# A change to a kernel

A Trainium2 kernel in raw Bass. Each change is traced through the code before it is run; then its result is given, and at the end why.

## The inputs

From the reference program:

~~~python
kernel_name = 'mk_flamingo_gated_d1_seqx_r4_635fb9'
~~~

The reference program's inputs, by name, type and shape:

~~~text
x: float32 [32, 128, 512]
ctx_512: float32 [32, 128, 128]
g_xattn: float32 [1]
g_ffn: float32 [1]
L0_xattn_Wq: float32 [2048, 512]
L0_xattn_w_kc_q: float32 [16, 128, 384]
L0_xattn_w_kc_kv: float32 [16, 128, 128]
L0_xattn_W_qr: float32 [16, 384, 64]
L0_xattn_W_kr: float32 [16, 128, 64]
L0_xattn_Wo: float32 [512, 2048]
L0_ffn_router: float32 [512, 8]
L0_ffn_w_up_gate: float32 [8, 512, 704]
L0_ffn_w_down: float32 [8, 352, 512]
L0_ffn_shared_w_up_gate: float32 [512, 2816]
L0_ffn_shared_w_down: float32 [1408, 512]
~~~

## The kernel

This version passes the check below. Parts that the changes do not touch are left out, as marked.

~~~python
from contextlib import ExitStack
import concourse.bass as bass
from concourse import mybir
F32 = mybir.dt.float32
BF16 = mybir.dt.bfloat16
I32 = mybir.dt.int32
F16 = mybir.dt.float16
ALU = mybir.AluOpType
ACT = mybir.ActivationFunctionType
AX = mybir.AxisListType
P = 128
NB = 32
# ... lines 13 to 15 left out
H = 16
# ... lines 17 to 40 left out
HI, LO = 0, 1
PASSES = ((HI, HI), (HI, LO), (LO, HI))
# ... lines 43 to 50 left out
def build(nc, x, kv_t, kv_n, gates, Wq, w_qk, W_qr, W_kr, w_kv, Wo_t, router, tables, w_shared, w_expert,
          route_const, token_ids, out):
    ctx = ExitStack()
    with ctx:
# ... lines 55 to 87 left out
        M_w = halves(M_region).rearrange("p (l h n) -> p l h n", l=2, h=H)
# ... lines 89 to 178 left out
        after = arena[:, h_rows_at:h_rows_at + 2 * IP + 4 * IP]
# ... lines 180 to 203 left out
        o_bank = [bank("o0"), bank("o1")]
        p_bank = bank("p_bank")
        m_bank = bank("m_bank")
        ab_bank = [score_bank[0], score_bank[1], o_bank[0], o_bank[1]]
        def piece_bank(q):
            return score_bank[1] if q % 2 == 1 and q < 6 else p_bank
        ctx_bank = [c_bank, t_bank]
        acc_bank = [o_bank[0], o_bank[1], t_bank, c_bank]
        gate_bank = [score_bank[0], p_bank]
        up_bank = [score_bank[1], m_bank]
        xd_bank = [o_bank[0], o_bank[1]]
# ... lines 215 to 226 left out
        m_mm, m_hi, m_lo = sem("m_mm"), sem("m_hi"), sem("m_lo")
# ... lines 228 to 242 left out
        lg_mm, lg_up, xn2_hi = sem("lg_mm"), sem("lg_up"), sem("xn2_hi")
# ... lines 244 to 250 left out
        gu_mm, silu_done, h_mul, h_hi, h_lo = sem("gu_mm"), sem("silu_done"), sem("h_mul"), sem("h_hi"), sem("h_lo")
# ... lines 252 to 258 left out
        xg_in = [sem(f"xg_in{i}") for i in range(4)]
        xgT_in = [sem(f"xgT_in{i}") for i in range(4)]
        hxT_in = [sem(f"hxT_in{i}") for i in range(4)]
        turn_begun, pad_zero = sem("turn_begun"), sem("pad_zero")
        xgate_mm, xup_mm, xsilu, xmul, xhh, xhl = (sem("xgate_mm"), sem("xup_mm"), sem("xsilu"), sem("xmul"), sem("xhh"),
                                                   sem("xhl"))
        xd_mm, xo_up = sem("xd_mm"), sem("xo_up")
        xo_out = [sem(f"xo_out{i}") for i in range(4)]
        now_done, r_in = sem("now_done"), sem("r_in")
        w_raw_in = [sem("w_raw_in0"), sem("w_raw_in1")]
        w_summed, seven_hi, seven_lo = sem("w_summed"), sem("seven_hi"), sem("seven_lo")
        x_summed = sem("x_summed")
        product_mm, m1_up, half_done = sem("product_mm"), sem("m1_up"), sem("half_done")
        block = ctx.enter_context(nc.Block())
        def wait(eng, s, c, per, it):
            if it is None:
                if c > 0:
                    eng.wait_ge(s, c)
            else:
                assert c > 0
                eng.wait_ge(s, it * per + c)
        def at(c, per, it):
            return c if it is None else it * per + c
        def run_steps(eng, step, last=LAST_STEP):
            for k in range(-12, LOOP_STEP):
                step(k, None)
            with eng.Fori(0, LOOPS) as it:
                for k in range(LOOP_STEP, LOOP_STEP + BODY):
# ... lines 287 to 296 stand in the diff
            return (gate_bank[1], up_bank[1], gate_bank[0], up_bank[0])[(7 * n + r) % 4][:, 0:HALF]
        def run_shared(step):
            for v in range(22, 89):
                step(v, None)
        def run_experts(eng, step, first=0, last=NS + 3):
            for k in range(first, 6):
                step(k, None)
            with eng.Fori(0, 3) as it:
                for k in range(6, 6 + 2 * TPX):
                    step(k, it)
            for k in range(6 + 6 * TPX, last):
                step(k, None)
        def attention_over(eng):
            for s, c in ((o_mm, NB), (x1_done, NB), (lg_mm, NB), (lg_up, NB), (xn2_ready, NB), (xn2_lo, NB),
                         (ropeN_step, 6 * NG)):
                eng.wait_ge(s, c)
            for p in range(2):
                for s in (x1_out, xn2_out):
                    eng.wait_ge(s[p], 16 * NB // 2)
        @block.sync
        def _(sp):
            def step(k, it):
                m = k % 8
                u = k + 3
                if within(u, NU):
                    wait(sp, share_lo, u + 1, 16, it)
                    if it is not None:
                        sp.sem_inc(turn_begun, 1)
# ... lines 325 to 343 left out
                    g = k // 8 + 2
                    if within(g, NG):
                        for s in range(2):
                            wait(sp, xn1_lo, 2 * g + s + 1, 4, it)
                            if it is not None:
                                sp.sem_inc(turn_begun, 1)
                            sp.dma_start_transpose(
                                xT1[g % 2].rearrange("p l t n -> p (l t) n")[:, :, s * S:(s + 1) * S],
                                xn1_rows[s].rearrange("p l n -> p (l n)")).then_inc(xT1_in[g % 2], 16)
                if m == 4:
                    g = k // 8 + 3
                    if within(g, NG) and g > 0:
                        wait(sp, xn1_lo, 2 * g, 4, it)
                        sp.dma_start(x_ln, x_g[at(g, 2, it)]).then_inc(xln_in, 16)
                if m == 5:
                    g = k // 8 - 1
                    for b in (2 * g + 4, 2 * g + 5):
                        if within(b, NB):
                            wait(sp, x1_out[b % 2], 16 * (b // 2 - 1), 32, it)
                            wait(sp, xn2_ready, b - 3, 4, it)
                            sp.dma_start(x1[b % 4], x[at(b, 4, it)]).then_inc(xres_in[b % 2], 16)
                if m in (6, 7):
                    b = 2 * (k // 8 - 1) + m - 6
                    if within(b, NB):
                        wait(sp, xn2_lo, b + 1, 4, it)
                        sp.dma_start(xn2_b[at(b, 4, it)],
                                     xn2_rows[b % 2][:, 0:2, :].rearrange("p l n -> p (l n)"))\
# ... lines 371 to 379 stand in the diff
                if within(b, NB):
                    wait(sp, lg_mm, b if b <= NB - 4 else b - 1, 4, it)
                    if b == NB - 3:
                        sp.wait_ge(ct_mm, NU)
                    if it is not None:
                        sp.sem_inc(turn_begun, 1)
                    sp.dma_start_transpose(xT2(b).rearrange("p l t n -> p (l t) n"),
                                           xn2_rows[b % 2].rearrange("p l n -> p (l n)")).then_inc(xT2_in[b % 2], 16)
            x_g = x.rearrange("(g b) s d -> g s b d", b=2)
            xn2_b = xn2_d.rearrange("(b s) n -> b s n", b=NB)
            xn2_g = xn2_d.rearrange("(g r) n -> g r n", g=8)
            def load_xs(g, it, parts=range(4)):
                for i in parts:
                    sp.dma_start_transpose(xs[g % 2].rearrange("p l t n -> p (l t) n")[:, :, i * S:(i + 1) * S],
                                           xn2_g[at(g, 2, it), i * S:(i + 1) * S]).then_inc(xs_in[g % 2], 16)
            wo_h = Wo_t.rearrange("(h k) n -> h k n", h=H)
            def load_m(h):
                wait(sp, m_mm, h - 3, 0, None)
                sp.dma_start(mf_ring[:, h % 4, 0:D], wo_h[h]).then_inc(wo_in[h % 4], 16)
                sp.dma_start(mf_ring[:, h % 4, D:], w_kv[h]).then_inc(wo_in[h % 4], 16)
            def load_wsh(n):
                sp.wait_ge(m_mm, H)
                wait(sp, wsh_lo, n - 2, 0, None)
                sp.dma_start(wsh_raw[:, n % 3, :], w_shared[n // 2, :, (n % 2) * PIECE:(n % 2 + 1) * PIECE])\
                    .then_inc(wsh_in[n % 3], 16)
            def load_wx(n, it):
                wait(sp, wx_lo, n - 1, 8, it)
# ... lines 407 to 430 left out
            for h in range(4):
                load_m(h)
            for k in range(-21, -12):
                step(k, None)
            for h in range(4, 8):
                load_m(h)
# ... lines 437 to 542 left out
        def _(pe):
            def step(k, it):
                m = k % 8
                u = k
                if within(u, NU):
                    b, hg = u // 4, u % 4
                    wait(pe, ct_lo, u + 1, 16, it)
                    if hg == 0:
                        wait(pe, x1_done, b - 1, 4, it)
                        if u == 0:
                            pe.wait_ge(m_lo, H)
                    n = 0
                    for h in range(4):
                        for a, w in PASSES:
                            mm = pe.matmul(o_bank[b % 2][:, :], lhsT=cT[u % 2][:, a, h, :], rhs=M_w[:, w, head_of(hg, h), :],
# ... lines 558 to 582 left out
                                rows = slice(s * R, (s + 1) * R)
                                mm = pe.matmul(score_bank[s][:, i * S:(i + 1) * S], lhsT=qT[g % 2][rows, a, mp, cols],
                                               rhs=kT[g % 2][rows, w, mp, cols], start=(n == 0), stop=(n == 2))
                    mm.then_inc(scored, 1)
                q = k + 12
                if within(q, 8 * NG):
                    g, j = q // 8, q % 8
                    wait(pe, pr_lo, q if q >= 6 else q - 1, 16, it)
                    if q in (0, 1):
                        pe.wait_ge(b_lo, 4 + 4 * q)
                    if q == 1:
                        pe.wait_ge(kr_lo, 1)
                    if j == 0:
                        wait(pe, xT1_in[g % 2], 32 * (g // 2 + 1), 32, it)
                    if j == 1:
                        wait(pe, ropeT_step, 5 * (g + 1), 10, it)
                    for half in range(2):
                        mp = 2 * (j // 2) + half
                        cols = slice(mp * P, (mp + 1) * P)
                        o = piece_bank(q)[:, half * 256:(half + 1) * 256]
                        if j % 2 == 0:
                            for n in range(3 * KT):
                                t, (a, w) = n // 3, PASSES[n % 3]
                                mm = pe.matmul(o, lhsT=B_w[:, a, t, cols], rhs=xT1[g % 2][:, w, t, :],
                                               start=(n == 0), stop=(n == 3 * KT - 1))
                        else:
                            for n, (a, w) in enumerate(PASSES):
# ... lines 610 to 618 stand in the diff
                if k % 8 in (7, 1):
                    b = 2 * (c - 1) if k % 8 == 7 else 2 * c - 3
                    if within(b, NB - 4):
                        wait(pe, lg_up, b, 4, it)
                        route(b, m_bank, it)
                    elif within(b, NB - 2):
                        pe.wait_ge(x1_done, NB - 1)
                        route(b, o_bank[0][:, (b % 2) * P:], None)
            def route(b, bank, it):
                wait(pe, xT2_in[b % 2], 16 * (b // 2 + 1), 32, it)
                if b == 0:
                    pe.wait_ge(router_split, 5)
                for n in range(3 * KT):
                    mm = pe.matmul(bank[:, 0:3 * E], lhsT=xT2(b)[:, n // KT, n % KT, :],
                                   rhs=router_w[:, n % KT].rearrange("p w e -> p (w e)"),
                                   start=(n == 0), stop=(n == 3 * KT - 1))
                mm.then_inc(lg_mm, 1)
            def fuse_m(h):
                pe.wait_ge(wo_in[h % 4], 32 * (h // 4 + 1))
                if h < 2:
                    pe.wait_ge(b_lo, 5 + h)
                else:
                    pe.wait_ge(m_lo, h - 1)
                pe.matmul(o_bank[h % 2][:, :], lhsT=mf_ring[:, h % 4, D:], rhs=mf_ring[:, h % 4, 0:D],
                          start=True, stop=True).then_inc(m_mm, 1)
            for half in range(2):
                for h in range(8):
# ... lines 646 to 670 left out
            def gate_up(v, it, parts=(0, 1)):
                g, m = v // JT, v % JT
                wait(pe, h_mul, v - 1, 22, it)
                if m == 0:
                    wait(pe, xs_in[g % 2], 64 * (g // 2 + 1), 64, it)
                if g == 0:
                    pe.wait_ge(wsh_lo, 2 * (m + 1))
                for c in parts:
                    dst = (gate_bank, up_bank)[c][v % 2]
                    for n in range(3 * KT):
                        t, (a, w) = n // 3, PASSES[n % 3]
                        col = t * 2 * P + c * P
                        mm = pe.matmul(dst[:, :], lhsT=wsh[m][:, a, col:col + P], rhs=xs[g % 2][:, w, t, :],
                                       start=(n == 0), stop=(n == 3 * KT - 1))
                if 1 in parts:
                    mm.then_inc(gu_mm, 1)
            def seven(v):
# ... lines 688 to 706 left out
                if n == 0:
                    pe.wait_ge(h_mul, v - 1)
# ... lines 709 to 720 left out
                if n == 0:
                    pe.wait_ge(h_mul, v)
# ... lines 723 to 733 left out
                if v == 8 * JT - 1:
                    down(v - 1, None)
            def down(v, it):
                g, m = v // JT, v % JT
                wait(pe, h_lo, v + 1, 22, it)
                for t in range(4):
                    if m == 0 and v > 0:
                        wait(pe, y_done, 4 * g - 3 + t, 8, it)
                    for n, (a, w) in enumerate(PASSES):
                        mm = pe.matmul(acc_bank[t][:, :], lhsT=hsh[v % 2][:, a, t * P:(t + 1) * P],
                                       rhs=wsh[m][:, w, KT * 2 * P:], start=(m == 0 and n == 0),
                                       stop=(m == JT - 1 and n == 2))
                    if v == 8 * JT - 1:
                        mm.then_inc(acc_mm, 1)
                if m == JT - 1 and v < 8 * JT - 1:
                    mm.then_inc(acc_mm, 1)
            for k in range(-12, NU - 1):
                step(k, None)
            gate_up(0, None)
            step(NU - 1, None)
            for k in range(NU, LAST_STEP + 1):
                step(k, None)
            pe.wait_ge(lg_up, NB - 4)
            gate_up(1, None)
            gate_up(2, None, (0,))
            pe.wait_ge(x1_done, NB)
            pe.wait_ge(lg_up, NB - 2)
# ... lines 761 to 770 stand in the diff
                    pe.wait_ge(h_mul, 3)
                    pe.matmul(gate_bank[0][:, 0:N8], lhsT=route_sb[:, 0:P], rhs=mask32, start=True, stop=True)
                    pe.matmul(gate_bank[0][:, N8:2 * N8], lhsT=route_sb[:, P:2 * P], rhs=mask32,
                              start=True, stop=True).then_inc(ranked, 1)
                    down(3, None)
                    pe.wait_ge(rank_up, 1)
                if v == 14:
                    pe.wait_ge(h_mul, 13)
                    pe.wait_ge(onehots, 8)
                    for n in range(2 * NB):
                        mm = pe.matmul(gate_bank[0][:, 0:NS], lhsT=low_is[:, n // NB, n % NB, :],
                                       rhs=high_is[:, n // NB, n % NB, :], start=(n == 0), stop=(n == 2 * NB - 1))
# ... lines 783 to 789 stand in the diff
            down(21, None)
            pe.wait_ge(h_mul, 22)
            pe.wait_ge(y_done, 8)
            def expert_step(k, it):
                if within(k, NS):
                    expert_gate_up(k, it)
                if within(k - 2, NS):
                    expert_down(k - 2, it)
            def expert_gate_up(i, it):
                e = i // TPX
                if i % TPX == 0:
                    wait(pe, wx_lo, 4 * (e + 1), 8, it)
                wait(pe, xgT_in[i % 4], 16 * (i // 4 + 1), 80, it)
                wait(pe, xmul, i - 1, 20, it)
                for c, (banks, done) in enumerate(((gate_bank, xgate_mm), (up_bank, xup_mm))):
                    for n in range(3 * KT):
                        t, (a, w) = n // 3, PASSES[n % 3]
                        col = t * 2 * I + c * I
                        mm = pe.matmul(banks[i % 2][:, 0:I], lhsT=xgT[i % 4][:, a, t, :],
                                       rhs=wx[e % 2][:, w, col:col + I], start=(n == 0), stop=(n == 3 * KT - 1))
                    mm.then_inc(done, 1)
            def expert_down(i, it):
                e = i // TPX
                wait(pe, hxT_in[i % 4], 16 * (i // 4 + 1), 80, it)
                wait(pe, xo_up, i - 1, 20, it)
                for j in range(IT):
                    for n, (a, w) in enumerate(PASSES):
                        col = KT * 2 * I + j * D
# ... lines 818 to 823 left out
            gate_up(22, None)
# ... lines 825 to 828 left out
            def shared_step(v):
                if SEVEN_FIRST <= v < 88:
                    seven(v)
                else:
                    if v < 88:
                        gate_up(v, None)
# ... lines 835 to 838 left out
        def _(act):
            def step(k, it):
                m = k % 8
                u = k + 4
                if within(u, NU):
                    wait(act, normed, u + 1, 16, it)
                    wait(act, pT_in[(u - 2) % 4], 16 * ((u - 2) // 4 + 1), 64, it)
                    act.copy(share[u % 2][:, HI, :], prob[:, u % 4].rearrange("p h n -> p (h n)"))\
                        .then_inc(share_hi, 1)
                c = k // 8
                if m in (5, 6):
                    b = 2 * (c - 1) + m - 5
                    if within(b, NB):
                        wait(act, xn2_rest, b + 1, 4, it)
                        act.copy(xn2_rows[b % 2][:, 1, :], xn2[:, b % 2, :]).then_inc(xn2_mid, 1)
                if m in (4, 5):
                    b = 2 * (c - 1) + m - 4
                    if within(b, NB):
                        wait(act, xn2_ready, b + 1, 4, it)
                        wait(act, xn2_out[b % 2], 16 * (b // 2), 32, it)
                        wait(act, xT2_in[b % 2], 16 * (b // 2), 32, it)
                        act.copy(xn2_rows[b % 2][:, HI, :], xn2[:, b % 2, :]).then_inc(xn2_hi, 1)
                if m == 2 and within(c + 2, NG):
                    g = c + 2
                    wait(act, xT1_in[(g - 1) % 2], 32 * ((g - 1) // 2 + 1), 32, it)
                    for s in range(2):
                        wait(act, xn1_ready, 2 * g + s + 1, 4, it)
                        act.copy(xn1_rows[s][:, HI, :], x_ln[:, s, :]).then_inc(xn1_hi, 1)
                if k % 2 == 1:
                    exps(k + 6, it)
                u = k + 2
                if within(u, NU):
                    wait(act, ct_mm, u + 1, 16, it)
                    act.copy(cT[u % 2][:, HI].rearrange("p h n -> p (h n)"), ctx_bank[u % 2][:, :]).then_inc(ct_hi, 1)
                if m == 2:
                    upper_piece(k + 12, it)
                if k % 2 == 0:
# ... lines 876 to 885 stand in the diff
                if within(u, NU):
                    wait(act, maxed, u + 1, 16, it)
                    for h in range(4):
                        mm = act.activation(prob[:, u % 4, h, :], score_bank[u % 2][:, h * S:(h + 1) * S], ACT.Exp,
                                            bias=neg_max[:, u % 4, h:h + 1], accum_out=den[:, u % 4, h:h + 1])
                    mm.then_inc(exped, 1)
            def upper_piece(q, it):
                if within(q, 8 * NG):
                    wait(act, pr_mm, q + 1, 16, it)
                    g, j = q // 8, q % 8
                    jp = slice(2 * (j // 2), 2 * (j // 2) + 2)
                    dst = (qT, kT)[j % 2][g % 2]
                    if q == 9:
                        act.wait_ge(b_mm, 4)
                    act.copy(dst[:, HI, jp, :],
                             piece_bank(q)[:, :].rearrange("p (m n) -> p m n", m=2)).then_inc(pr_hi, 1)
            def split_wsh(n):
                act.wait_ge(wsh_in[n % 3], 16 * (n // 3 + 1))
                act.copy(wsh[n // 2][:, HI, (n % 2) * PIECE:(n % 2 + 1) * PIECE], wsh_raw[:, n % 3, :])\
                    .then_inc(wsh_hi, 1)
            def split_wx(n, it):
                e, r = n // 4, n % 4
                wait(act, wx_in[n % 2], 16 * (n // 2 + 1), 64, it)
                if r == 0:
                    wait(act, xd_mm, TPX * (e - 1), 2 * TPX, it)
                act.copy(wx[e % 2][:, HI, r * XPIECE:(r + 1) * XPIECE], wx_raw[:, n % 2, :]).then_inc(wx_hi, 1)
            def upper_a(half):
                act.wait_ge(a_mm, half + 1)
                act.copy(A_w[:, HI, 8 * half:8 * half + 8, :].rearrange("p h r -> p (h r)"),
                         ab_bank[half][:, :]).then_inc(a_hi, 1)
            def upper_wq(h):
                if h % 4 == 0:
                    act.wait_ge(wq_in[h // 4], 16)
                act.copy(Wq_w[h // 8][:, HI, h % 8, :], Wq_sb[:, h, :]).then_inc(wq_hi, 1)
            def upper_b(n):
                act.wait_ge(b_mm, n + 1)
                act.copy(B_w[:, HI, n % KT, (n // KT) * 512:(n // KT + 1) * 512],
                         ab_bank[(n + 2) % 4][:, :]).then_inc(b_hi, 1)
            upper_a(0)
            for h in range(8):
                upper_wq(h)
            upper_a(1)
            for k in range(FIRST_STEP, -12):
                step(k, None)
            for n in range(4):
                upper_wq(8 + 2 * n)
                upper_wq(9 + 2 * n)
                upper_b(n)
            act.wait_ge(kr_in, 16)
            act.copy(Kr_w[:, HI, :], kr_stage).then_inc(kr_hi, 1)
            act.wait_ge(const_in, 64)
            act.activation(tanh_sb, gate_sb, ACT.Tanh).then_inc(tanh_done, 1)
            for n in range(4, 8):
                upper_b(n)
            def silu_step(v, it):
                wait(act, gu_mm, v + 1, 22, it)
                act.activation(silu[v % 2], gate_bank[v % 2][:, :], ACT.Silu).then_inc(silu_done, 1)
            run_steps(act, step, NU)
            silu_step(0, None)
# ... lines 945 to 957 stand in the diff
                    split_wsh(7 + 2 * v)
                if v == 3:
                    act.wait_ge(gap_done, 1)
                    act.activation(rt_exp, rt_gap, ACT.Exp).then_inc(exp_done, 1)
                if v == 16:
                    act.wait_ge(slots_mm, 1)
                if 16 <= v < 20:
                    split_wx(v - 16, None)
            def expert_step(k, it):
                e = (k - 2) // TPX + 1
                if k >= 2 and e < E and (k - 2) % TPX in (0, 2, 4, 6):
                    split_wx(4 * e + (k - 2) % TPX // 2, it)
                if within(k, NS):
                    wait(act, xgate_mm, k + 1, 20, it)
                    act.activation(silu[k % 2][:, 0:I], gate_bank[k % 2][:, 0:I], ACT.Silu).then_inc(xsilu, 1)
                i = k - 2
                if within(i, NS):
                    wait(act, xd_mm, i + 1, 20, it)
                    wait(act, xo_out[i % 4], 16 * (i // 4), 80, it)
                    act.copy(xo[:, i % 4, :], xd_bank[i % 2][:, :]).then_inc(xo_up, 1)
            def seven_upper(i):
                act.wait_ge(w_summed, 4 * (i + 1))
                act.copy(w_seven[i][:, HI].rearrange("p n t k -> p (n t k)"),
                         w_sums.rearrange("p n t k -> p (n t k)")).then_inc(seven_hi, 1)
            def act_experts(k, it):
                expert_step(k, it)
                if it is None and k in (74, 76, 78):
                    seven_upper((k - 74) // 2)
            run_experts(act, act_experts, 0, NS)
            silu_step(22, None)
# ... lines 988 to 991 left out
            def seven_step(v):
# ... lines 993 to 996 left out
                act.copy(m1_sb, seven_bank(n, 0)).then_inc(m1_up, 1)
# ... lines 998 to 1001 left out
            def shared_step(v, it):
                if 22 < v < SEVEN_FIRST:
                    silu_step(v, it)
# ... lines 1005 to 1010 left out
        def _(dve):
            def lower(dst, src, hi):
                return dve.tensor_tensor(dst, src, hi, ALU.subtract)
            def step(k, it):
# ... lines 1015 to 1034 left out
                if within(u, NU):
                    wait(dve, share_hi, u + 1, 16, it)
                    lower(share[u % 2][:, LO, :], prob[:, u % 4].rearrange("p h n -> p (h n)"),
                          share[u % 2][:, HI, :]).then_inc(share_lo, 1)
                if k % 4 == 3 and within(k // 4, NB):
# ... lines 1040 to 1042 left out
                    if b == 0:
                        dve.wait_ge(tanh_done, 1)
                    dve.scalar_tensor_tensor(out=x1[b % 4], in0=o_bank[b % 2][:, :], scalar=tanh_sb[:, 0:1],
                                             in1=x1[b % 4], op0=ALU.mult, op1=ALU.add).then_inc(x1_done, 1)
                u = k + 2
                if within(u, NU):
                    wait(dve, ct_hi, u + 1, 16, it)
                    lower(cT[u % 2][:, LO].rearrange("p h n -> p (h n)"), ctx_bank[u % 2][:, :],
                          cT[u % 2][:, HI].rearrange("p h n -> p (h n)")).then_inc(ct_lo, 1)
                links(*((2, 3) if m == 0 else (6,)))
                if k % 2 == 0:
                    row_max(k + 6, it)
                if m == 4:
                    norm_2(1, g2, g1, it)
                q = k + 12
                if within(q, 8 * NG):
                    wait(dve, pr_hi, q + 1, 16, it)
                    g, j = q // 8, q % 8
                    jp = slice(2 * (j // 2), 2 * (j // 2) + 2)
                    dst = (qT, kT)[j % 2][g % 2]
                    lower(dst[:, LO, jp, :], piece_bank(q)[:, :].rearrange("p (m n) -> p m n", m=2),
                          dst[:, HI, jp, :]).then_inc(pr_lo, 1)
                if m == 2 and within(c + 2, NG):
                    for s in range(2):
                        wait(dve, xn1_hi, 2 * (c + 2) + s + 1, 4, it)
                        lower(xn1_rows[s][:, LO, :], x_ln[:, s, :], xn1_rows[s][:, HI, :]).then_inc(xn1_lo, 1)
                links(*((4, 5) if m == 0 else (7, 8, 9, 10, 11)))
                if m == 1:
# ... lines 1071 to 1080 stand in the diff
                        logits_of(b, m_bank if b < NB - 4 else o_bank[0][:, (b % 2) * P:], it)
                if k % 4 == 3 and within(k // 4, NB):
                    b = k // 4
                    wait(dve, x1_done, b + 1, 4, it)
                    dve.bn_stats(stats[:, b % 2, :], x1[b % 4]).then_inc(stat2, 1)
                if m == 6 and within(c + 3, NG):
                    g = c + 3
                    wait(dve, xln_in, 16 * (g + 1), 32, it)
# ... lines 1089 to 1095 stand in the diff
            def row_max(u, it):
                if within(u, NU):
                    wait(dve, scored, u // 2 + 1, 8, it)
                    dve.tensor_reduce(neg_max[:, u % 4, :], score_bank[u % 2][:, :].rearrange("p (h n) -> p h n", h=4),
                                      AX.X, ALU.max, negate=True).then_inc(maxed, 1)
            def rsqrt_link(i, g2, g1, it):
                has2, has1 = within(g2, NG), within(g1, NG)
                cols = slice(0 if has2 else 2, 4 if has1 else 2)
                v, y, n = var_eps[:, cols], rstd[:, cols], newton[:, cols]
                if i == 1:
                    for j in range(cols.start, cols.stop):
                        ins = dve.bn_aggr(mean_var[:, j, :], stats[:, j, :])
                    ins.then_inc(rsqrt_step, 1)
                    return
                wait(dve, rsqrt_step, RSQRT_OPS * g1 + i - 1, 2 * RSQRT_OPS, it)
                if i == 2:
                    ins = dve.tensor_scalar(v, mean_var[:, cols, 1], EPS, None, ALU.add)
                elif i == 3:
                    ins = dve.tensor_scalar(shifted[:, cols].bitcast(I32), v.bitcast(I32), 1, None,
                                            ALU.arith_shift_right)
                elif i == 4:
                    ins = dve.tensor_scalar(y.bitcast(I32), shifted[:, cols].bitcast(I32), -1.0, RSQRT_SEED,
                                            ALU.mult, ALU.add)
                elif i in (5, 9):
                    ins = dve.tensor_tensor(n, v, y, ALU.mult)
                elif i == 6:
                    ins = dve.tensor_tensor(n, n, y, ALU.mult)
                elif i == 7:
# ... lines 1124 to 1146 left out
            def lower_a(half):
                dve.wait_ge(a_hi, half + 1)
                lower(A_w[:, LO, 8 * half:8 * half + 8, :].rearrange("p h r -> p (h r)"), ab_bank[half][:, :],
                      A_w[:, HI, 8 * half:8 * half + 8, :].rearrange("p h r -> p (h r)")).then_inc(a_lo, 1)
            def lower_wq(h):
                dve.wait_ge(wq_hi, h + 1)
                lower(Wq_w[h // 8][:, LO, h % 8, :], Wq_sb[:, h, :], Wq_w[h // 8][:, HI, h % 8, :])\
                    .then_inc(wq_lo[0], 1)
            def lower_b(n):
                dve.wait_ge(b_hi, n + 1)
                cols = slice((n // KT) * 512, (n // KT + 1) * 512)
                lower(B_w[:, LO, n % KT, cols], ab_bank[(n + 2) % 4][:, :], B_w[:, HI, n % KT, cols]).then_inc(b_lo, 1)
# ... lines 1159 to 1170 left out
            lower(Kr_w[:, LO, :], kr_stage, Kr_w[:, HI, :]).then_inc(kr_lo, 1)
# ... lines 1172 to 1183 left out
            def hidden(v, it):
                wait(dve, silu_done, v + 1, 22, it)
                dve.tensor_tensor(h32[v % 2], silu[v % 2], up_bank[v % 2][:, :], ALU.mult).then_inc(h_mul, 1)
                wait(dve, h_mul, v + 1, 22, it)
                dve.tensor_copy(hsh[v % 2][:, HI, :], h32[v % 2]).then_inc(h_hi, 1)
                wait(dve, h_hi, v + 1, 22, it)
                lower(hsh[v % 2][:, LO, :], h32[v % 2], hsh[v % 2][:, HI, :]).then_inc(h_lo, 1)
# ... lines 1191 to 1222 left out
            def choose():
                ramp = route_sb[:, 2 * P:2 * P + E].unsqueeze(1).broadcast_to([P, NB, E])
                source = logits
                for c in range(2):
                    link(dve.tensor_reduce(rt_top[:, c, :], source, AX.X, ALU.max))
                    link(dve.tensor_tensor(per(rt_a), source, tiles(rt_top[:, c, :]), ALU.is_equal))
                    link(dve.tensor_tensor(per(rt_a), per(rt_a), ramp, ALU.mult))
                    link(dve.tensor_reduce(rt_rev[:, c, :], per(rt_a), AX.X, ALU.max))
                    link(dve.tensor_tensor(per(rt_hot[:, c, :]), ramp, tiles(rt_rev[:, c, :]), ALU.is_equal))
                    if c == 0:
                        link(dve.scalar_tensor_tensor(out=per(rt_b), in0=per(rt_hot[:, 0, :]), scalar=-3.0e38,
                                                      in1=logits, op0=ALU.mult, op1=ALU.add))
                        source = per(rt_b)
                dve.tensor_tensor(mask32, rt_hot[:, 0, :], rt_hot[:, 1, :], ALU.add).then_inc(masked, 1)
                dve.tensor_tensor(rt_gap, rt_top[:, 1, :], rt_top[:, 0, :], ALU.subtract).then_inc(gap_done, 1)
                dve.memset(rt_sum[:, 0, 0:P], 0.0)
                link(dve.memset(rt_sum[:, 1, 0:P], 0.0))
# ... lines 1240 to 1255 left out
                link(dve.tensor_scalar(rt_valid, rt_pos, float(CAP), None, ALU.is_lt))
                link(dve.tensor_scalar(rt_c, rt_rev[:, c, :], -float(CAP), float(E * CAP), ALU.mult, ALU.add))
                link(dve.tensor_tensor(rt_pos, rt_pos, rt_c, ALU.add))
                link(dve.tensor_tensor(rt_c, rt_pos, rt_valid, ALU.mult))
                link(dve.tensor_copy(slot_of[:, :, c], rt_c))
                link(dve.tensor_scalar(rt_c, rt_valid, -2.0 * E * CAP, 2.0 * E * CAP, ALU.mult, ALU.add))
                link(dve.tensor_tensor(rt_c, rt_c, rt_pos, ALU.add))
                link(dve.tensor_copy(slot_high_i[:, c, :], rt_c))
                link(dve.tensor_scalar(slot_high_i[:, c, :], slot_high_i[:, c, :], 7, None, ALU.arith_shift_right))
                link(dve.tensor_copy(slot_high[:, c, :], slot_high_i[:, c, :]))
                link(dve.scalar_tensor_tensor(out=slot_low[:, c, :], in0=slot_high[:, c, :], scalar=-float(P),
                                              in1=rt_c, op0=ALU.mult, op1=ALU.add))
                link(dve.tensor_scalar(rt_c, rt_share[:, c, :], tanh_sb[:, 1:2], None, ALU.mult))
                dve.tensor_tensor(weight_of[:, :, c], rt_c, rt_valid, ALU.mult).then_inc(routed, 1)
                dve.wait_ge(routed, c + 1)
            def low_hot(r):
                c, rows = r // 2, slice(r % 2 * 16, r % 2 * 16 + 16)
                dve.tensor_tensor(low_is[:, c, rows, :], ramp_up[:, 0:P].unsqueeze(1).broadcast_to([P, 16, P]),
                                  slot_low[:, c, rows].unsqueeze(2).broadcast_to([P, 16, P]),
                                  ALU.is_equal).then_inc(onehots, 1)
            def high_hot(r):
                c, rows = r // 2, slice(r % 2 * 16, r % 2 * 16 + 16)
                link(dve.tensor_tensor(high_is[:, c, rows, :],
                                       ramp_up[:, 0:NS].unsqueeze(1).broadcast_to([P, 16, NS]),
                                       slot_high[:, c, rows].unsqueeze(2).broadcast_to([P, 16, NS]), ALU.is_equal))
                dve.tensor_tensor(high_is[:, c, rows, :], high_is[:, c, rows, :],
                                  token_sb[:, rows].unsqueeze(2).broadcast_to([P, 16, NS]),
                                  ALU.mult).then_inc(onehots, 1)
# ... lines 1284 to 1300 stand in the diff
                if v == 5:
                    place()
                if v == 6:
                    slots(0)
                if v == 7:
                    slots(1)
                if 8 <= v < 12:
                    low_hot(v - 8)
                if v == 11:
                    add_shared(0, None)
                if 9 <= v < 13:
                    high_hot(v - 9)
                if v == 13:
                    dve.wait_ge(slots_mm, 1)
                    dve.tensor_scalar(slot_tokens, gate_bank[0][:, 0:NS], float(TOKEN_MID), None,
                                      ALU.add).then_inc(slots_up, 1)
            add_shared(1, None)
            def expert_step(k, it):
                if within(k, NS):
                    wait(dve, xsilu, k + 1, 20, it)
                    wait(dve, xup_mm, k + 1, 20, it)
                    dve.tensor_tensor(h32[k % 2][:, 0:I], silu[k % 2][:, 0:I], up_bank[k % 2][:, 0:I],
                                      ALU.mult).then_inc(xmul, 1)
                    wait(dve, xmul, k + 1, 20, it)
                    wait(dve, hxT_in[(k - 2) % 4], 16 * ((k - 2) // 4 + 1), 80, it)
                    dve.tensor_copy(h_rows[k % 2][:, HI, 0:I], h32[k % 2][:, 0:I]).then_inc(xhh, 1)
                    wait(dve, xhh, k + 1, 20, it)
                    lower(h_rows[k % 2][:, LO, 0:I], h32[k % 2][:, 0:I], h_rows[k % 2][:, HI, 0:I]).then_inc(xhl, 1)
# ... lines 1329 to 1332 left out
            def hidden_seven(v):
# ... lines 1334 to 1358 left out
                dve.tensor_tensor(h32[v % 2], silu[v % 2], h32[v % 2], ALU.mult).then_inc(h_mul, 1)
                dve.wait_ge(h_mul, v + 1)
                dve.tensor_copy(hsh[v % 2][:, HI, :], h32[v % 2]).then_inc(h_hi, 1)
                dve.wait_ge(h_hi, v + 1)
                lower(hsh[v % 2][:, LO, :], h32[v % 2], hsh[v % 2][:, HI, :]).then_inc(h_lo, 1)
                if m == 0:
                    add_shared(g - 1, None, (2, 3))
            def x_combine(g, m):
                t = (m - 4) // 3
                if m in (4, 7):
# ... lines 1369 to 1375 left out
                    link(dve.tensor_tensor(x32.rearrange("p j i s -> p j (i s)"), rows[:, HI], rows[:, LO], ALU.add))
# ... lines 1377 to 1383 left out
                if m in (6, 9):
                    link(dve.tensor_copy(combined[g % 2][:, HI, :, t, :], x_sums))
                    lower(combined[g % 2][:, LO, :, t, :], x_sums, combined[g % 2][:, HI, :, t, :]).then_inc(x_summed, 1)
            def shared_step(v, it):
                g, m = v // JT, v % JT
                if v < SEVEN_FIRST:
                    hidden(v, it)
# ... lines 1391 to 1404 left out
        def _(pool):
# ... lines 1406 to 1408 left out
            def step(k, it):
# ... lines 1410 to 1429 left out
                if m == 0 and within(c + 2, NG):
# ... lines 1431 to 1444 left out
                    link(pool.tensor_tensor(kvT[g % 2][:, LO, :], rope_a, kvT[g % 2][:, HI, :], ALU.subtract), 5)
                if m == 3 and within((k + 5) // 8, NG):
# ... lines 1447 to 1462 left out
                    link(pool.tensor_tensor(kvN[g % 2][:, LO], a, kvN[g % 2][:, HI], ALU.subtract), 6)
                if it is None and (k - FFN_FIRST) % 2 == 0 and within((k - FFN_FIRST) // 2, 12):
                    lower_wsh((k - FFN_FIRST) // 2)
            def lower_wsh(n):
                pool.wait_ge(wsh_hi, n + 1)
                cols = slice((n % 2) * PIECE, (n % 2 + 1) * PIECE)
                pool.tensor_tensor(wsh[n // 2][:, LO, cols], wsh_raw[:, n % 3, :], wsh[n // 2][:, HI, cols],
# ... lines 1470 to 1475 left out
            for h in range(1, H, 2):
                pool.wait_ge(wq_hi, h + 1)
                pool.tensor_tensor(Wq_w[h // 8][:, LO, h % 8, :], Wq_sb[:, h, :], Wq_w[h // 8][:, HI, h % 8, :],
# ... lines 1479 to 1486 left out
            def lower_wx(n, it):
                e, cols = n // 4, slice((n % 4) * XPIECE, (n % 4 + 1) * XPIECE)
                wait(pool, wx_hi, n + 1, 8, it)
                pool.tensor_tensor(wx[e % 2][:, LO, cols], wx_raw[:, n % 2, :], wx[e % 2][:, HI, cols],
# ... lines 1491 to 1515 left out
            def seven_lower(i):
                pool.wait_ge(seven_hi, i + 1)
                pool.tensor_tensor(w_seven[i][:, LO].rearrange("p n t k -> p (n t k)"),
# ... lines 1519 to 1617 left out
~~~

## The check

Each version is built for the chip and then run in the instruction-level simulator with its race detector on. The run must end, and the outputs must be finite and agree with the reference within bounds. A version can fail by a data race, a semaphore race, a deadlock, NaN or inf, wrong values, a read of memory that it has not written, or a refusal by the build. The simulator fills memory that was never written with NaN and refuses most reads of bytes that still belong to an earlier tile. The race detector takes semaphore waits and drains, with what follows from them, as order. Queue order serves between TensorE's matmuls and transposes, except in the row-tile case below; on another engine it does not order a compute instruction's write after an earlier compute instruction's read, whatever the distance. It also counts as data races, when nothing orders them, two engines on one PSUM bank and 32-partition quadrant, reads included; two matmuls from different row tiles of one tiling mode into one bank and quadrant; and two Pool instructions in which different Q7 cores both read or both write the same 16 partitions, the cores being counted from each operand's start partition. A wait on an engine's compute instruction covers its earlier compute instructions. Most reads of SBUF or PSUM bytes last written under another tensor's name are refused, padding included.

## Change 1, to the kernel above

~~~diff
--- before.py
+++ after.py
@@ -287,10 +287,14 @@
                     step(k, it)
             for k in range(LOOP_STEP + BODY * LOOPS, last + 1):
                 step(k, None)
+        def fused_in(k):
+            if -12 <= k < -7:
+                return (2 * (k + 12), 2 * (k + 12) + 1)
+            return (k + 17,) if -7 <= k < -1 else ()
         def within(i, n):
             return 0 <= i < n
         def last_route(b):
-            return p_bank[:, (b % 2) * P:]
+            return p_bank if b == NB - 2 else m_bank
         def head_of(hg, h):
             return 8 * (hg // 2) + 2 * h + hg % 2
         def seven_bank(n, r):
@@ -371,9 +375,10 @@
                             .then_inc(xn2_out[b % 2], 16)
                 if m == 6:
                     turn_xn2(2 * (k // 8 - 1), it)
-                if -12 <= k < -8:
-                    load_m(2 * (k + 12) + 8)
-                    load_m(2 * (k + 12) + 9)
+                if -12 <= k < -2:
+                    for h in fused_in(k + 4):
+                        if h >= 8:
+                            load_m(h)
                 if it is None and (k - FFN_FIRST) % 2 == 1 and within((k - FFN_FIRST + 1) // 2, 12):
                     load_wsh((k - FFN_FIRST + 1) // 2)
             def turn_xn2(b, it):
@@ -610,9 +615,8 @@
                                 mm = pe.matmul(o, lhsT=Kr_w[:, a, cols], rhs=kvT[g % 2][:, w, :],
                                                start=(n == 0), stop=(n == 2))
                     mm.then_inc(pr_mm, 1)
-                if -12 <= k < -4:
-                    fuse_m(2 * (k + 12))
-                    fuse_m(2 * (k + 12) + 1)
+                for h in fused_in(k):
+                    fuse_m(h)
                 misc(k, it)
             def misc(k, it):
                 c = k // 8
@@ -761,10 +765,14 @@
             down(0, None)
             gate_up(2, None, (1,))
             pe.wait_ge(silu_done, 2)
-            for b in (NB - 2, NB - 1):
-                route(b, last_route(b), None)
+            route(NB - 2, last_route(NB - 2), None)
             down(1, None)
+            pe.wait_ge(h_mul, 2)
+            route(NB - 1, last_route(NB - 1), None)
+            pe.wait_ge(lg_up, NB - 1)
+            gate_up(3, None, (0,))
             pe.wait_ge(lg_up, NB)
+            gate_up(3, None, (1,))
             for v in range(22):
                 if v == 4:
                     pe.wait_ge(masked, 1)
@@ -783,7 +791,7 @@
                     mm.then_inc(slots_mm, 1)
                     down(13, None)
                     pe.wait_ge(slots_up, 1)
-                if v > 2:
+                if v > 3:
                     gate_up(v, None)
                 if v not in (0, 1, 2, 4, 14):
                     down(v - 1, None)
@@ -876,10 +884,9 @@
                     exps(k + 6, it)
                 if m != 2:
                     upper_piece(k + 12, it)
-                if -12 <= k < -4:
-                    for h in (2 * (k + 12), 2 * (k + 12) + 1):
-                        act.wait_ge(m_mm, h + 1)
-                        act.copy(M_w[:, HI, h, :], o_bank[h % 2][:, :]).then_inc(m_hi, 1)
+                for h in fused_in(k):
+                    act.wait_ge(m_mm, h + 1)
+                    act.copy(M_w[:, HI, h, :], o_bank[h % 2][:, :]).then_inc(m_hi, 1)
                 if it is None and (k - FFN_FIRST) % 2 == 0 and within((k - FFN_FIRST) // 2, 12):
                     split_wsh((k - FFN_FIRST) // 2)
             def exps(u, it):
@@ -945,13 +952,14 @@
             for k in range(NU + 1, LAST_STEP + 1):
                 step(k, None)
             silu_step(1, None)
+            silu_step(2, None)
             attention_over(act)
-            for v in range(1, 22):
+            for v in range(3, 22):
                 if v == 4:
                     act.wait_ge(ranked, 1)
                     act.copy(rt_rank, gate_bank[0][:, 0:N8])
                     act.copy(rt_count, gate_bank[0][:, N8:2 * N8]).then_inc(rank_up, 1)
-                if v > 1:
+                if v > 2:
                     silu_step(v, None)
                 if 3 <= v < 8:
                     split_wsh(6 + 2 * v)
@@ -1071,10 +1079,9 @@
                     norm_1(g1, it)
                 if m == 3:
                     norm_2(0, g2, g1, it)
-                if -12 <= k < -4:
-                    for h in (2 * (k + 12), 2 * (k + 12) + 1):
-                        dve.wait_ge(m_hi, h + 1)
-                        lower(M_w[:, LO, h, :], o_bank[h % 2][:, :], M_w[:, HI, h, :]).then_inc(m_lo, 1)
+                for h in fused_in(k):
+                    dve.wait_ge(m_hi, h + 1)
+                    lower(M_w[:, LO, h, :], o_bank[h % 2][:, :], M_w[:, HI, h, :]).then_inc(m_lo, 1)
                 if m in (0, 2):
                     b = 2 * c - 4 if m == 0 else 2 * c - 3
                     if within(b, NB - 2):
@@ -1089,7 +1096,7 @@
                     for s in range(2):
                         dve.bn_stats(stats[:, 2 + s, :], x_ln[:, s, :]).then_inc(stat1, 1)
             def logits_of(b, bank, it):
-                wait(dve, lg_mm, b + 1 if b < NB - 4 else b // 2 * 2 + 2, 4, it)
+                wait(dve, lg_mm, NB - 2 if NB - 4 <= b < NB - 2 else b + 1, 4, it)
                 parts = bank[:, 0:3 * E].rearrange("p (w e) -> p e w", w=3)
                 dve.tensor_reduce(logits[:, b, :] if it is None else logits[:, bass.ds(at(b, 4, it), 1), :],
                                   parts if it is None else parts.unsqueeze(1), AX.X, ALU.add).then_inc(lg_up, 1)
@@ -1284,17 +1291,17 @@
             ramp_up = route_sb[:, 2 * P + E:]
             hidden(0, None)
             hidden(1, None)
-            for b in (NB - 2, NB - 1):
-                logits_of(b, last_route(b), None)
+            logits_of(NB - 2, last_route(NB - 2), None)
             def lower_wsh(n):
                 dve.wait_ge(wsh_hi, n + 1)
                 cols = slice((n % 2) * PIECE, (n % 2 + 1) * PIECE)
                 lower(wsh[n // 2][:, LO, cols], wsh_raw[:, n % 3, :], wsh[n // 2][:, HI, cols]).then_inc(wsh_lo, 1)
+            hidden(2, None)
+            logits_of(NB - 1, last_route(NB - 1), None)
             attention_over(dve)
-            for v in range(2, 22):
+            choose()
+            for v in range(3, 22):
                 hidden(v, None)
-                if v == 2:
-                    choose()
                 if 3 <= v < 8:
                     lower_wsh(6 + 2 * v)
                     lower_wsh(7 + 2 * v)
~~~

### Trace

1. The diff, hunk by hunk.
 - `fused_in(k)` is new, and `last_route` becomes `p_bank` for b=30 and `m_bank` for b=31.
 - SP: `load_m(8..15)` is respread (`mf_ring`, `wo_in`, `m_mm`).
 - PE: `fuse_m` is respread (`o_bank`, `m_mm`).
 - PE tail: route 30, down(1), route 31 and gate_up(3) move ahead of the v loop; the loop condition becomes `v > 3`.
 - ACT: the M_w HI copies are respread (`m_hi`); `silu_step(2)` moves before `attention_over`.
 - DVE: the M_w LO writes are respread (`m_lo`); the `lg_mm` threshold in `logits_of` changes; hidden(2), the two late logits and `choose()` are reordered.

2. Which h does each step handle? `fused_in`: k=-12 gives 0,1; -11 gives 2,3; -10 gives 4,5; -9 gives 6,7; -8 gives 8,9; then -7:10, -6:11, -5:12, -4:13, -3:14, -2:15. k=-1 and later give (), as do k below -12. That is sixteen in order, matching `m_lo, H`. PE, ACT and DVE all use the same function. The loop and the tail get nothing.

3. SP calls `fused_in(k + 4)`: k=-12 loads 8,9; -11:10; -10:11; -9:12; -8:13; -7:14; -6:15; -5 to -3 load none. With h 0 to 7 loaded before step -12, each h is loaded once. Slot reuse: `wait(sp, m_mm, h - 3, 0, None)` for h=15 needs 12, so h=11, the previous user of slot 3, has been consumed. `wo_in[3]` then reaches 128 = 32*(15//4+1), which is what fuse_m(15) awaits.

4. Can SP now stall in a cycle? SP step -12 waits m_mm 6 (PE -10), as before. Step -11 needs 7 and -10 needs 8 (PE -9); -9 needs 9 and -8 needs 10 (PE -8); -7 needs 11 (PE -7); -6 needs 12 (PE -6). The old code held SP in step -9 until m_mm 12, then at PE -7, so only SP -5 now starts later relative to PE. PE -6 takes slot 3 from SP -10. The xT1 transpose for g=1 is in SP step -5 and is used by PE -4. The x_ln load for g=2 (SP -4) is used by DVE -2. The residual x1 load (SP -3) is used by DVE from step 3. Some SP lines of the step are left out; no printed consumer closes a cycle.

5. PE/ACT/DVE in steps -4 to -2: fuse_m(15) at PE -2 waits `m_lo, h - 1` = 14, which is h=13, from DVE -4. ACT copies h=15 after its piece copy, DVE lowers it after its own piece, and PE fuses after its piece, so M work comes late in each step. PE step 0 waits m_lo 16 from DVE -2. At k=-2 ACT also copies the first cT; its matmul line is left out, but that wait stands ahead of the M copy and PE's fuse at -2 needs only DVE -4. No cycle follows from the printed lines.

6. `o_bank[h%2]` safety: fuse h overwrites after DVE's lower of h-2 (m_lo h-1), which itself followed the ACT copy through m_hi. The attention output first writes `o_bank[0]` at k=0, behind `pe.wait_ge(m_lo, H)`. For u=1 in `o_bank[1]` the same wait covers it, since all 16 lowers are in. `mf_ring` stays live longer, to m_mm 16; `load_wsh` waits `m_mm, H`, so that reuse stays ordered. The layout lines are left out.

7. Tail on PE, with numbers. gate_up(1) fills `p_bank`/`m_bank`. gate_up(2) part 0 fills score0, down(0) waits h_lo 1, and part 1 fills score1 with gu_mm 3. Route 30 overwrites `p_bank`: `silu_done, 2` shows silu(1) has read it. Route 31 overwrites `m_bank`: `h_mul, 2` shows hidden(1) has read it. gate_up(3) part 0 overwrites `p_bank` after `lg_up, NB - 1` = 31, which is logits_of(30). Part 1 overwrites `m_bank` after lg_up 32. Every PSUM reader is therefore finished before its bank is rewritten. The skill's PSUM page makes same bank and quadrant the unit of collision; DVE reading p_bank while PE writes m_bank is two banks.

8. `logits_of` thresholds: b=28 and 29 wait 30, as before, since they share `o_bank[0]`. b=30 waits 31 and b=31 waits 32. In the old code both late ones waited 32 because both sat in p_bank; separate banks remove that need. For b<28 it is b+1, unchanged in loop form.

9. Deadlock in the tail? DVE: hidden(1), logits 30 (lg_mm 31 comes before PE's down(1)), hidden(2) needs silu_done 3. ACT issues silu(2) before `attention_over`, on gu_mm 3, already issued by PE ahead of route 30. Had silu(2) stayed after `attention_over`, it would wait lg_up 32 while DVE sat in hidden(2); the moved line closes that. logits 31 waits lg_mm 32: PE needs h_lo 2, h_mul 2 and xT2_in for b=31, whose SP transpose waits lg_mm 30. All are reachable.

10. Buffer reuse by early hidden(2): silu[0] was read by hidden(0); gu_mm 3 follows gate_up(2)'s own wait `h_mul` 1. h32[0] is still read by lower(0), and hsh[0] by down(0): gu_mm 3 comes after down(0), which waited h_lo 1, and TensorE matmuls complete in order per the skill's TensorE page. hidden(3) is covered likewise: gu_mm 4 follows down(1) and h_lo 2; silu[1] follows h_mul 2. Aliases with attention memory: these same slots were already written by v=0 and v=1 before `attention_over`.

11. Weights for gate_up(3): `wsh_lo, 2*(m+1)` = 8; Pool lowers pieces 0 to 11. DVE's first wsh_lo increment (n=12) still follows hidden(3), hence PE's passing that wait. ACT's split(12) still follows `attention_over`, so no new increment can meet it.

12. `choose()` follows `attention_over`, which waits lg_up 32, so all logits exist. PE at v=4 waits masked 1 and h_mul 3 before writing ranks to gate_bank[0]; h_mul 3 implies silu(2) has read it. down(2) runs at v=3, down(3) inside v=4, each once. ACT runs silu 1, 2, then 3 to 21: no repeat or gap. PE's `v > 3` skips exactly the hoisted gate_up(3). `gap_done` at ACT v=3 comes from choose, which needs nothing from ACT v=3.

13. Weighing: values are unchanged, only order and banks move. The riskiest new access is gate_up(3) rewriting `p_bank` and `m_bank` right behind the routes, closed by the `lg_up` waits for NB-1 and NB. Residual risk lies in unprinted layout and SP lines around steps -5 to -2. The forecast is that it passes.

Verdict before the run: it passes the check (chance of passing: 87 in 100).

### Result

The version passed the check.

## Why change 1 passed

A near version deadlocked:

~~~text
DeadlockException: Deadlock detected!
simulate(): machine quiescent with 5 timeline(s) still parked — deadlock:
  Core 0: DVE waits for an instruction of its own.
  The program has branches, so an instruction said to be still to come may never run.
  Core 0: DVE is stuck at I-18098 (EventSemaphore, just after kernel.py:1100): lg_up (Sem169) is 31 and must be >= 32. DVE I-18108 (TensorReduce, kernel.py:1100) would add 1, but comes 7 instructions after this wait, on the same engine.
[cut]
~~~

From that version to this one:

~~~diff
--- before.py
+++ after.py
@@ -953,11 +953,12 @@
                 step(k, None)
             silu_step(1, None)
+            silu_step(2, None)
             attention_over(act)
-            for v in range(1, 22):
+            for v in range(3, 22):
                 if v == 4:
                     act.wait_ge(ranked, 1)
                     act.copy(rt_rank, gate_bank[0][:, 0:N8])
                     act.copy(rt_count, gate_bank[0][:, N8:2 * N8]).then_inc(rank_up, 1)
-                if v > 1:
+                if v > 2:
                     silu_step(v, None)
                 if 3 <= v < 8:
@@ -1296,10 +1297,10 @@
                 cols = slice((n % 2) * PIECE, (n % 2 + 1) * PIECE)
                 lower(wsh[n // 2][:, LO, cols], wsh_raw[:, n % 3, :], wsh[n // 2][:, HI, cols]).then_inc(wsh_lo, 1)
+            hidden(2, None)
+            logits_of(NB - 1, last_route(NB - 1), None)
             attention_over(dve)
-            for v in range(2, 22):
+            choose()
+            for v in range(3, 22):
                 hidden(v, None)
-                if v == 2:
-                    logits_of(NB - 1, last_route(NB - 1), None)
-                    choose()
                 if 3 <= v < 8:
                     lower_wsh(6 + 2 * v)
~~~

The likeliest break is the end of attention. `attention_over` waits for `lg_up` to reach `NB` = 32, and the last of those increments comes from `logits_of(NB - 1, ...)` on DVE itself.

The near version called `attention_over(dve)` first and ran that call only inside the loop at `v == 2`, after `hidden(2)`. Its message says exactly this: `lg_up` is 31, and the DVE TensorReduce I-18108 that would add 1 comes 7 instructions after the wait I-18098. The deciding rule comes from the message and the code: an engine's in-order stream cannot pass a wait whose increment stands later in that stream.

Here `hidden(2, None)` and `logits_of(NB - 1, ...)` stand before `attention_over(dve)`. `hidden(2)` waits `silu_done` 3, so `silu_step(2, None)` also had to move before `attention_over(act)`. Otherwise ACT would wait for `lg_up` 32 while DVE waited for ACT (not run). PE feeds both: `gu_mm` 3 comes from `gate_up(2, None, (1,))`, and `lg_mm` 32 from route 31 after `h_mul` 2, neither needing `lg_up` 32.

Bank reuse holds too: `gate_up(3)` overwrites `p_bank` after `lg_up` 31 and `m_bank` after `lg_up` 32.

On a chip. No chip run of this version is shown, and a pass in the simulator leaves that open.

The trace in hindsight. The forecast was right. Step 9 decided it: it walks DVE through logits 30, `hidden(2)` and logits 31, and closes the ACT half with "the moved line closes that". It does not name DVE's own self-wait. Step 12 uses `attention_over` as proof that all logits exist without saying that logits 31 must precede it.

Steps 1 and 6 are false in a detail. Step 1 says that route 30, down(1) and route 31 move ahead of the v loop; they already stood before it, and only `gate_up(3)` moves out of it. Step 6 puts u=1 in `o_bank[1]`; the code writes `o_bank[b % 2]` with `b = u // 4`, so u=1 uses `o_bank[0]` and `o_bank[1]` first serves u=4. Neither slip changes the forecast. Step 4 places the `xT1` transpose in SP step -5, but the line that selects that step is left out. Steps 4 to 6 also rest on unprinted step or layout lines. The pass settles these doubts for the simulator only.

To carry over. When work that increments a semaphore is delayed past a collective wait such as `attention_over`, check on each engine that its own increments stand before that wait, and that whatever those increments depend on from another engine stands before that engine's copy of the wait.
